# A change to a kernel

A Trainium2 kernel in raw Bass. Each change is traced through the code before it is run; then its result is given, and at the end why.

## The inputs

From the reference program:

~~~python
kernel_name = 'mk_gnn_ffn_d2_gnn_r8_52bdd5'
~~~

The reference program's inputs, by name, type and shape:

~~~text
x: float32 [6250, 256]
src: int32 [200000]
dst: int32 [200000]
edge_type_8: int32 [200000]
L0_gnn_weight: float32 [8, 256, 256]
L0_gnn_h_bias: float32 [256]
L0_gnn_loop_weight: float32 [256, 256]
L0_ffn_W_gat: float32 [256, 16]
L0_ffn_att_src: float32 [4, 4]
L0_ffn_att_dst: float32 [4, 4]
L0_ffn_b_gat: float32 [16]
L0_ffn_ln_gamma: float32 [16]
L0_ffn_ln_beta: float32 [16]
L0_ffn_W1: float32 [4, 256, 512]
L0_ffn_b1: float32 [4, 512]
L0_ffn_W2: float32 [4, 512, 256]
L0_ffn_b2: float32 [4, 256]
L0_ffn_edge_index: int32 [2, 131072]
L1_gnn_W_self: float32 [256, 256]
L1_gnn_W_neigh: float32 [256, 256]
L1_ffn_W_fx: float32 [256, 512]
L1_ffn_b_fx: float32 [512]
L1_ffn_W_x: float32 [256, 512]
L1_ffn_b_x: float32 [512]
L1_ffn_W_slice: float32 [64, 64]
L1_ffn_b_slice: float32 [64]
L1_ffn_W_q: float32 [64, 64]
L1_ffn_W_k: float32 [64, 64]
L1_ffn_W_v: float32 [64, 64]
L1_ffn_W_out: float32 [512, 256]
L1_ffn_b_out: float32 [256]
L1_ffn_temperature: float32 [1, 8, 1, 1]
~~~

## The kernel

This version passes the check below. Parts that the changes do not touch are left out, as marked.

~~~python
from contextlib import ExitStack
import concourse.bass as bass
from concourse import mybir
F32 = mybir.dt.float32
I32 = mybir.dt.int32
BF16 = mybir.dt.bfloat16
F16 = mybir.dt.float16
F32R = mybir.dt.float32r
ALU = mybir.AluOpType
ACT = mybir.ActivationFunctionType
AX_X = mybir.AxisListType.X
P = 128
D = 256
KH = D // P
N = 6250
NW = -(-N // P)
# ... lines 17 to 21 left out
GROUP = 8
BODY = 16
RING = 24
NT = -(-E // (P * BODY)) * BODY
NG = NT // GROUP
GROWS = 98
RANGED = 17
EARLY = 528
EGROUP = 4
EGROUPS = EARLY // EGROUP
# ... lines 32 to 42 left out
FLAT = 1 << LOGF
# ... lines 44 to 51 left out
HALFW = 25
# ... lines 53 to 62 left out
DLOWS = (DENSE << LOGD) // (GROUP * P)
HEADS, EXPERTS = 4, 4
HE = HEADS * EXPERTS
SRCW = HE + HEADS
# ... lines 67 to 69 left out
ACCW = D + 1
BANK = 512
# ... lines 72 to 106 left out
        self.eng, self.sem, self.n = eng, sem, 0
# ... lines 108 to 112 left out
def front(nc, b, m):
    STATED = 7
    with Phase(nc) as ctx:
        sem = lambda name: ctx.semaphore(name)
        sb = lambda name, shape, dt=F32: ctx.enter_context(nc.sbuf_tensor(name, shape, dt))
# ... lines 118 to 146 left out
        eslot = sb("c_eslot", [P, EARLY], I32)
        ediff = sb("c_ediff", [P, EARLY], I32)
        widest = sb("c_widest", [1, 2], I32)
        rows = sb("c_rows", [GROWS, 2, GROUP * P], I32)
        inside = sb("c_inside", [GROWS, 2, GROUP * P])
# ... lines 152 to 167 left out
        def _(eng):
# ... lines 169 to 175 left out
            eng.dma_start(b.esrc[:, :], m["src_cols"][:, 0:EARLY]).then_inc(columned, 16)
# ... lines 177 to 184 left out
        def _(eng):
# ... lines 186 to 188 left out
            g.did(eng.iota(b.ramp[:, :], pattern=[[1, 2 * P]], base=0, channel_multiplier=0,
# ... lines 190 to 231 left out
        def _(eng):
# ... lines 233 to 268 left out
            place = lambda x, rows: x[:, :].unsqueeze(2).broadcast_to([rows, 2, rows])
            one = lambda rows: b.ident[0:rows, 0:rows].unsqueeze(1).broadcast_to([rows, 2, rows])
# ... lines 271 to 284 left out
            p.did(eng.tensor_scalar(eslot[:, :], edsti[:, 0:EARLY], ENODES - 1, 3, ALU.bitwise_and, ALU.logical_shift_left))
            p.settled()
            p.did(eng.tensor_scalar(slot[:, :], slot[:, :], 1.0, None, ALU.add))
            p.did(eng.scalar_tensor_tensor(eslot[:, :], eslot[:, :], 1.0, etype[:, 0:EARLY], ALU.add, ALU.add))
            p.settled()
            p.did(eng.scalar_tensor_tensor(eslot[:, :], edsti[:, 0:EARLY], float(ELIMIT), eslot[:, :], ALU.is_lt, ALU.mult))
            p.did(eng.scalar_tensor_tensor(b.erow[:, :], esrc[:, :], float(RELS), etype[:, :],
                                           ALU.mult, ALU.add))
            by_group = lambda t: t.rearrange("p (g t) -> p g t", t=GROUP)
# ... lines 294 to 299 left out
            p.did(eng.tensor_reduce(widest[:, 0:1], across[0:1, 1, :, EARLY // GROUP // 2:GROWS], mybir.AxisListType.XY, ALU.max))
# ... lines 301 to 303 left out
            p.did(eng.tensor_tensor(by_early(ediff[:, :]), by_early(edsti[:, 0:EARLY]),
                                    ebasis[:, :].unsqueeze(2).broadcast_to([P, EGROUPS, EGROUP]), ALU.subtract))
            p.did(eng.tensor_tensor(by_group(b.edst[:, :]), by_group(edsti[:, :]),
                                    basis[:, :].unsqueeze(2).broadcast_to([P, NG, GROUP]), ALU.subtract))
# ... lines 308 to 316 left out
            p.did(eng.scalar_tensor_tensor(b.edst[:, 0:EARLY], ediff[:, :], float(ENODES), eslot[:, :], ALU.is_lt, ALU.mult))
            p.did(eng.scalar_tensor_tensor(b.edst[:, EARLY:NT], b.edst[:, EARLY:NT], float(P), slot[:, EARLY:NT], ALU.is_lt, ALU.mult))
# ... lines 319 to 321 left out
            p.did(eng.tensor_scalar(b.edst[:, :], b.edst[:, :], -1.0, None, ALU.add))
# ... lines 323 to 370 left out
TALLIED = GT // GROUP
# ... lines 372 to 377 left out
def relation_table(nc, b, m):
    OUTS = RELS * D // BANK + 1
    BANKS = 3
# ... lines 381 to 384 left out
    RING = 8
# ... lines 386 to 389 left out
    tiles_at = lambda n, lead: [t for t in range(EARLY * n // STEPS + lead, EARLY * (n + 1) // STEPS + lead) if 0 <= t < EARLY]
    assert FLIPPED[-1] + 12 < EARLY
    with Phase(nc) as ctx:
        sem = lambda name: ctx.semaphore(name)
        sb = lambda name, shape, dt=F32: ctx.enter_context(nc.sbuf_tensor(name, shape, dt))
        pb = lambda name: ctx.enter_context(nc.psum_tensor(name, [P, BANK], F32))
# ... lines 396 to 405 left out
        ring = sb("r_ring", [P, RING, ACCW])
        onehot = [sb(f"r_onehot{s}", [P, P]) for s in range(RING)]
# ... lines 408 to 410 left out
        product = [pb(f"r_product{c}") for c in range(BANKS)]
        sums = [pb(f"r_sums{s}") for s in range(2)]
# ... lines 413 to 426 left out
        gathered = [sem(f"r_gathered{s}") for s in range(RING)]
        parted = sem("r_parted")
        matched = [sem(f"r_matched{s}") for s in range(2)]
        summed = sem("r_summed")
# ... lines 431 to 433 left out
        table = m["table1"].rearrange("(w p) c -> w p c", p=P)
        rows = m["rows1"].rearrange("(w p) d -> w p d", p=P)
        @block.sync
        def _(eng):
# ... lines 438 to 445 left out
            eng.dma_start(m["scr_edst"], b.edst[:, :]).then_inc(kept, 16)
            for w in range(NW):
                eng.wait_ge(evacuated, (w + 1) * OUTS)
                eng.dma_start(table[w], stage[w % 2][:, :]).then_inc(stored[w % 2], 16)
# ... lines 450 to 458 left out
        def _(eng):
            eng.iota(digits[:, 0, :], pattern=[[1, P]], base=0, channel_multiplier=0).then_inc(numbered, 1)
            eng.iota(odd[:, 0:1], pattern=[[0, 1]], base=0, channel_multiplier=1).then_inc(numbered, 1)
            eng.memset(ring[:, :, D:ACCW], 1.0).then_inc(numbered, 1)
# ... lines 463 to 465 left out
            for t in range(EARLY):
                if t >= RING:
                    eng.wait_ge(summed, t - RING + 1)
                    eng.sem_inc(cleared, 1)
                eng.indirect_dma_start(ring[:, t % RING, 0:D], None, m["rows1"], bass.IndirectOffsetOnAxis(
                    ap=b.esrc[:, t:t + 1], axis=0)).then_inc(gathered[t % RING], 16)
        @block.vector
        def _(eng):
            v = Chain(eng, sorting)
            order = Sorted(v)
            def sort():
# ... lines 477 to 534 left out
                for k in range(LOGF + 1, LOGE + 1):
# ... lines 536 to 546 left out
                    for side in range(2):
                        eng.wait_ge(flipdone, 2 * across + side + 1)
                        v.did(eng.tensor_tensor(
                            into[:, side * BANK:(side + 1) * BANK].rearrange("f (b p) -> f b p", p=P),
                            flipped[side][:, :].rearrange("f (b p) -> f b p", p=P),
                            change[:, k - LOGF - 1, :].unsqueeze(1).broadcast_to([P, SIDE, P]), ALU.mult))
# ... lines 553 to 567 left out
                    for side in range(2):
                        eng.wait_ge(flipdone, 2 * back + side + 1)
                        v.did(eng.tensor_copy(into[:, side * BANK:(side + 1) * BANK], flipped[side][:, :]))
# ... lines 571 to 579 left out
            def add(g):
# ... lines 581 to 583 left out
                for side, mask in ((0, b.ewithin), (1, b.ebeyond)):
                    window = b.x[:, bass.ds(w + side, 1), :].rearrange("p a c -> p (a c)")
                    count = b.counted[:, bass.ds(w + side, 1)]
                    eng.scalar_tensor_tensor(window, sums[g % 2][:, 0:D], mask[:, g:g + 1], window,
                                             ALU.mult, ALU.add).then_inc(added, 1)
                    eng.scalar_tensor_tensor(count, sums[g % 2][:, D:ACCW], mask[:, g:g + 1], count,
# ... lines 590 to 599 left out
            for t in range(EARLY):
                if t % 2 == 0:
                    wait_if(eng, summed, t - RING + 1)
                    eng.tensor_scalar(onehot[t % RING][:, :], b.ramp[:, 0:P], b.edst[:, t:t + 1], None,
# ... lines 604 to 613 left out
        def _(eng):
# ... lines 615 to 624 left out
            def multiply(w, c):
                n = OUTS * w + c
                wait_if(eng, evacuated, n - BANKS + 1)
                for k in range(KH):
                    if c < OUTS - 1:
                        mm = eng.matmul(product[n % BANKS][:, :], xt[w % 2][:, k, :],
                                        b.weights[:, k, 2 * c:2 * c + 2, :].rearrange("p r o -> p (r o)"),
                                        start=(k == 0), stop=(k == KH - 1))
                    else:
                        mm = eng.matmul(product[n % BANKS][:, 0:D], xt[w % 2][:, k, :], b.loopw[:, k, :],
                                        start=(k == 0), stop=(k == KH - 1))
                mm.then_inc(multiplied, 1)
            def gather_sum(t):
# ... lines 638 to 641 left out
                eng.wait_ge(gathered[t % RING], 16 * (t // RING + 1))
                eng.matmul(sums[g % 2][:, 0:ACCW], onehot[t % RING][:, :], ring[:, t % RING, :],
# ... lines 644 to 665 left out
        def _(eng):
# ... lines 667 to 671 left out
            def evacuate(w, c):
# ... lines 673 to 676 left out
                if c < OUTS - 1:
                    eng.activation(stage[w % 2][:, c * BANK:(c + 1) * BANK], product[n % BANKS][:, :],
                                   ACT.Copy).then_inc(evacuated, 1)
                else:
                    eng.activation(b.acc[:, w, 0:D], product[n % BANKS][:, 0:D], ACT.Copy).then_inc(evacuated, 1)
            def match(t):
                n = t // 2
                wait_if(eng, matched[1], n - 1)
                eng.activation(away[n % 2][:, :], b.ramp[:, 0:P], ACT.Abs, bias=b.edst[:, t:t + 1], scale=-1.0).then_inc(parted, 1)
                wait_if(eng, summed, t - RING + 1)
                eng.wait_ge(parted, n + 1)
                eng.activation(onehot[t % RING][:, :], away[n % 2][:, :], ACT.Relu, bias=b.ones[:, 0:1],
                               scale=-1.0).then_inc(matched[1], 1)
            copy(0)
            for w in range(NW):
                if w + 1 < NW:
                    copy(w + 1)
                for c in range(OUTS):
                    evacuate(w, c)
                    for t in tiles_at(step_of(w, c), RING - 1):
# ... lines 697 to 708 left out
def relation_sums(nc, b, m, table):
    ONEHOTS = 12
    RING = 19
    SIGNS = 12
    LEAD = 8
    HIGHS = 3
    CAT = ACCW + 7
    SUMS = 2
    SLOTS = (3, 10)
    TILES = NT - EARLY
    GROUPS = TILES // GROUP
# ... lines 720 to 723 left out
    bias_at = [TILES // 2 + GROUP * j for j in range(RUNS)]
# ... lines 725 to 728 left out
    with Phase(nc) as ctx:
        sem = lambda name: ctx.semaphore(name)
        sb = lambda name, shape, dt=F32: ctx.enter_context(nc.sbuf_tensor(name, shape, dt))
        ring = sb("e1_ring", [P, RING, ACCW])
        onehot = [sb(f"e1_onehot{s}", [P, P]) for s in range(ONEHOTS)]
        sums = [ctx.enter_context(nc.psum_tensor(f"e1_sums{s}", [P, BANK], F32)) for s in range(SUMS)]
# ... lines 735 to 740 left out
        half = sb("d_half", [P, FLAT // 2])
        keys = [ctx.enter_context(nc.psum_tensor(f"d_keys{s}", [P, FLAT], F32)) for s in range(2)]
        digits = half[:, :].bitcast(I32).rearrange("p (n q) -> p n q", q=P)
        sign = [sb(f"k_sign{s}", [P, P], BF16) for s in range(SIGNS)]
        hot = [sb(f"k_hot{s}", [P, GROUP, NW], BF16) for s in range(HIGHS)]
# ... lines 746 to 753 left out
        high = sb("d_high", [P, DLOWS], I32)
        lowest = sb("d_lowest", [P, DENSE], I32)
        highest = sb("d_highest", [P, DENSE], I32)
        window = sb("d_window", [P, DENSE], I32)
        over = sb("d_over", [P, DENSE])
        origin = sb("d_origin", [P, DENSE])
        sides = sb("d_sides", [P, 2, DENSE])
        worst = sb("d_worst", [P, 3])
        turning = ctx.enter_context(nc.psum_tensor("e1_turning", [P, BANK], F32))
        product = ctx.enter_context(nc.psum_tensor("e1_product", [P, BANK], F32))
        signed = sem("k_signed")
        highed = sem("k_highed")
        tallied = sem("k_tallied")
        emptied = sem("k_emptied")
        flipped = sem("e1_flipped")
        laid = sem("e1_laid")
        multiplied = sem("e1_multiplied")
        merged = sem("e1_merged")
        restored = sem("e1_restored")
        offset = sem("e1_offset")
# ... lines 774 to 776 left out
        gathered = [sem(f"e1_gathered{s}") for s in range(RING)]
        matched = sem("e1_matched")
        summed = sem("e1_summed")
# ... lines 780 to 809 left out
        def _(eng):
            def pair(side, reach):
                cut = lambda x: x[:, :].rearrange("p (a o c) -> p a o c", o=2, c=reach)
                eng.activation(half[:, :].rearrange("p (a c) -> p a c", c=reach), cut(keys[side])[:, :, 1, :],
# ... lines 814 to 854 left out
            def sign_of(t):
                wait_if(eng, tallied, t - SIGNS + 1)
                eng.activation(sign[t % SIGNS][:, :], b.ramp[:, 0:P], ACT.Sign, bias=b.low[:, t:t + 1],
# ... lines 858 to 867 left out
        def _(eng):
            eng.memset(ring[:, :, D:ACCW], 1.0).then_inc(counted, 1)
            eng.iota(digits[:, 0, :], pattern=[[1, P]], base=0, channel_multiplier=0).then_inc(numbered, 1)
            eng.iota(odd[:, 0:1], pattern=[[0, 1]], base=0, channel_multiplier=1).then_inc(numbered, 1)
            for t in range(TILES):
                if t >= RING:
                    eng.wait_ge(summed, t - RING + 1)
                    eng.sem_inc(cleared, 1)
                eng.indirect_dma_start(ring[:, t % RING, 0:D], None, table, bass.IndirectOffsetOnAxis(
                    ap=b.erow[:, EARLY + t:EARLY + t + 1], axis=0)).then_inc(gathered[t % RING], 16)
        @block.vector
        def _(eng):
            v = Chain(eng, ordered)
            def compare(side, out, reach, rising):
                runs = "p (a u b o c) -> p a u b o c"
                cut = lambda x: x[:, :].rearrange(runs, u=2, b=rising, o=2, c=reach)
                above = half[:, :].rearrange("p (a u b c) -> p a u b c", u=2, b=rising, c=reach)
# ... lines 885 to 888 left out
            def rise(side, out, reach):
                cut = lambda x: x[:, :].rearrange("p (a o c) -> p a o c", o=2, c=reach)
                above = half[:, :].rearrange("p (a c) -> p a c", c=reach)
                v.did(eng.tensor_tensor(cut(out)[:, :, 0, :], cut(keys[side])[:, :, 0, :], above, ALU.min))
                v.did(eng.tensor_tensor(cut(out)[:, :, 1, :], cut(keys[side])[:, :, 0, :], above, ALU.max))
            def sort():
# ... lines 895 to 940 left out
                for k in range(LOGF + 1, LOGD + 1):
# ... lines 942 to 949 left out
                    v.did(eng.tensor_tensor(
                        keys[1][:, :].rearrange("f (b p) -> f b p", p=P),
                        keys[0][:, :].rearrange("f (b p) -> f b p", p=P),
                        change[:, k - LOGF - 1, :].unsqueeze(1).broadcast_to([P, BLOCKS, P]), ALU.mult))
# ... lines 954 to 1008 left out
                v.did(eng.tensor_scalar(first[:, :], keys[1][:, 0:BANK], float(NP - P), None, ALU.min))
                v.settled()
                v.did(eng.tensor_tensor(gap[:, :], keys[1][:, BANK:FLAT], first[:, :], ALU.subtract))
# ... lines 1012 to 1014 left out
                v.did(eng.tensor_tensor(by_group(near[:, :]), by_group(held[:, :]),
                                        first[:, :].rearrange("p (u q) -> p u q", q=P).unsqueeze(2).broadcast_to(
# ... lines 1017 to 1052 left out
                v.did(eng.tensor_tensor(spread(held), spread(target),
                                        origin[:, :].unsqueeze(1).unsqueeze(3).broadcast_to([P, BLOCKS, DENSE, DPARTS]),
# ... lines 1055 to 1067 left out
            def add(g):
                n = EARLY // GROUP + g
                w = eng.value_load(b.wbase[0:1, n:n + 1], min_val=0, max_val=NW - 1)
                eng.wait_ge(summed, (g + 1) * GROUP)
                wait_if(eng, added, adds(g))
                if joined.n:
                    joined.settled()
                for side, mask in ((0, b.within), (1, b.beyond)):
                    window = b.accs[:, bass.ds(w + side, 1), :].rearrange("p a c -> p (a c)")
                    eng.scalar_tensor_tensor(window, sums[g % SUMS][:, 0:ACCW], mask[:, n:n + 1], window,
                                             ALU.mult, ALU.add).then_inc(added, 1)
                if g < TALLIED:
                    eng.tensor_tensor(b.times[:, :], b.times[:, :], sums[g % SUMS][:, CAT:CAT + NW], ALU.add).then_inc(added, 1)
            def mark(u):
                wait_if(eng, tallied, GROUP * (u - HIGHS + 1))
                eng.tensor_tensor(hot[u % HIGHS][:, :, :], b.ramp[:, 0:NW].unsqueeze(1).broadcast_to([P, GROUP, NW]),
                                  b.high[:, GROUP * u:GROUP * (u + 1)].unsqueeze(2).broadcast_to([P, GROUP, NW]),
                                  ALU.is_equal).then_inc(highed, 1)
            def lay(c, f):
                eng.wait_ge(flipped, c * FILLS + f + 1)
                wait_if(eng, multiplied, c)
                eng.tensor_copy(turned[:, :, 2 * f * P:2 * (f + 1) * P],
                                turning[:, :].rearrange("p (k n) -> p k n", k=KH)).then_inc(laid, 1)
            def join(c, g):
                eng.wait_ge(multiplied, c + 1)
                wait_if(eng, added, adds(g))
                if joined.n:
                    joined.settled()
                joined.did(eng.tensor_tensor(b.acc[:, c, :], b.acc[:, c, :], product[:, 0:ACCW], ALU.add))
            def lift(j):
                eng.wait_ge(restored, 16)
                eng.wait_ge(offset, 16)
                eng.tensor_tensor(b.x[:, RUN * j:RUN * (j + 1), :], b.x[:, RUN * j:RUN * (j + 1), :],
                                  bias[:, :].unsqueeze(1).broadcast_to([P, RUN, D]), ALU.add).then_inc(biased, 1)
            sorting = sort()
            summing = 0
            eng.memset(b.times[:, :], 0.0).then_inc(emptied, 1)
            eng.wait_ge(emptied, 1)
            mark(0)
            for t in range(TILES):
                wait_if(eng, summed, t - ONEHOTS + 1)
                eng.tensor_scalar(onehot[t % ONEHOTS][:, :], b.ramp[:, 0:P], b.edst[:, EARLY + t:EARLY + t + 1], None,
                                  ALU.is_equal).then_inc(matched, 1)
                if t % GROUP == 2 and t // GROUP + 1 < TALLIED:
                    mark(t // GROUP + 1)
                if t % GROUP == 4 and t // GROUP >= 1:
                    add(summing)
                    summing += 1
                if t - 1 in put_at:
                    c, f = put_at[t - 1]
                    if f < FILLS:
                        lay(c, f)
# ... lines 1120 to 1133 left out
        def _(eng):
# ... lines 1135 to 1140 left out
            def spread(n):
                eng.wait_ge(asked, n + 1)
                for side in range(2):
                    mm = eng.matmul(keys[1][:, side * BANK:(side + 1) * BANK].rearrange("p (u q) -> p u q", q=P),
# ... lines 1145 to 1148 left out
            def put(c, f):
# ... lines 1150 to 1157 left out
                if f == FILLS:
                    eng.wait_ge(laid, (c + 1) * FILLS)
                    wait_if(eng, merged, c)
                    for q in range(RELS):
                        at = P - ENODES - ENODES * q
                        eng.matmul(product[:, D:ACCW], b.nodes[:, at:at + P], b.counted[:, c * RELS + q:c * RELS + q + 1],
                                   start=(q == 0), stop=(q == RELS - 1))
                for r in (2 * (f - FILLS), 2 * (f - FILLS) + 1):
                    for k in range(KH):
                        mm = eng.matmul(product[:, 0:D], turned[:, k, :].rearrange("p (n r) -> p r n", r=RELS)[:, r, :],
# ... lines 1168 to 1170 left out
            def tally(t):
                eng.wait_ge(signed, t + 1)
                eng.wait_ge(highed, t // GROUP + 1)
                eng.matmul(sums[t // GROUP % SUMS][:, CAT:CAT + NW], sign[t % SIGNS][:, :],
                           hot[t // GROUP % HIGHS][:, t % GROUP, :], start=False, stop=(t % GROUP == GROUP - 1),
                           skip_group_check=True).then_inc(tallied, 1)
            for t in range(TILES):
# ... lines 1178 to 1182 left out
                g = t // GROUP
                if t % GROUP == 0:
                    wait_if(eng, added, adds(g - SUMS + 1))
                if t % GROUP and t < GT:
                    tally(t)
                eng.wait_ge(matched, t + 1)
                eng.wait_ge(gathered[t % RING], 16 * (t // RING + 1))
                eng.matmul(sums[g % SUMS][:, 0:ACCW], onehot[t % ONEHOTS][:, :], ring[:, t % RING, :],
                           start=(t % GROUP == 0), stop=(t % GROUP == GROUP - 1)).then_inc(summed, 1)
                if t % GROUP == 0 and t < GT:
                    tally(t)
def neighbour_sums(nc, b, table, halves):
    ONEHOTS = BODY
    MARKS = 8
    TIMES = 3
    AHEAD = 8
    FROM = DENSE * DTILES
    TILES = NT - FROM
    GROUPS = DENSE * DGROUPS
    COUPLES = ((0, DENSE - 1), (1, DENSE - 2), (2, DENSE - 3), (3, DENSE - 4))
    assert DENSE == 2 * len(COUPLES)
    COUPLE = 2 * DGROUPS
    block = lambda k: COUPLES[k // COUPLE][k % 2]
# ... lines 1206 to 1212 left out
    chunks = lambda k: [(0, wide(k) * P)] if wide(k) * P <= BANK else [(0, wide(k) * P // 2), (wide(k) * P // 2, wide(k) * P // 2)]
# ... lines 1214 to 1218 left out
        groups_at[at].append(k)
    def part(n, q):
        c = next(c for c, couple in enumerate(COUPLES) if n in couple)
        q += DWINDOWS[COUPLES[c][0]] if n == COUPLES[c][1] else 0
        return total[banks[c][q // 2]][:, q % 2, :]
    def column(tile):
        return tile % BLOCKS * P + tile // BLOCKS
    with Phase(nc) as ctx:
        sem = lambda name: ctx.semaphore(name)
        sb = lambda name, shape, dt=F32: ctx.enter_context(nc.sbuf_tensor(name, shape, dt))
        ring = sb("e2_ring", [P, RING, D])
        onehot = [sb(f"e2_onehot{s}", [P, P]) for s in range(ONEHOTS)]
        rampw = sb("e2_rampw", [P, DWIDE * P], F16)
        rampr = sb("e2_rampr", [P, P], BF16)
        zeros = sb("e2_zeros", [P, BANK], BF16)
        row = [sb(f"e2_row{s}", [P, 2, P], BF16) for s in range(MARKS // 2)]
        place = [sb(f"e2_place{s}", [P, DWIDE * P], BF16) for s in range(MARKS)]
        times = [sb(f"e2_times{s}", [P, DWIDE * P], F32R) for s in range(TIMES)]
        loads = sb("e2_loads", [P, AHEAD, 2, D], F32R)
        sums = [ctx.enter_context(nc.psum_tensor(f"e2_sums{s}", [P, BANK], F32)) for s in range(2)]
        tally = [ctx.enter_context(nc.psum_tensor(f"e2_tally{s}", [P, BANK], F32)) for s in range(2)]
        total = [ctx.enter_context(nc.psum_tensor(f"e2_total{s}", [P, 2, D], F32)) for s in range(TOTALS)]
        numbered = sem("e2_numbered")
        cleared = sem("e2_cleared")
        gathered = [sem(f"e2_gathered{s}") for s in range(RING)]
        matched = sem("e2_matched")
        summed = sem("e2_summed")
# ... lines 1246 to 1254 left out
        def _(eng):
            for g in range(GROUPS):
# ... lines 1257 to 1260 left out
                eng.dma_start(loads[:, g % AHEAD, :, :].rearrange("p n d -> p (n d)").bitcast(F32),
                              halves[bass.ds(low, P), :]).then_inc(fetched[g % AHEAD], 16)
# ... lines 1263 to 1273 left out
        @block_ctx.gpsimd
        def _(eng):
            eng.iota(rampw[:, :], pattern=[[1, DWIDE * P]], base=0, channel_multiplier=0,
                     allow_small_or_imprecise_dtypes=True).then_inc(numbered, 1)
            eng.iota(rampr[:, :], pattern=[[1, P]], base=0, channel_multiplier=0,
                     allow_small_or_imprecise_dtypes=True).then_inc(numbered, 1)
            eng.memset(zeros[:, :], 0.0).then_inc(numbered, 1)
            for t in range(TILES):
                if t >= RING:
                    eng.wait_ge(summed, t - RING + 1)
                    eng.sem_inc(cleared, 1)
                eng.indirect_dma_start(ring[:, t % RING, :], None, table, bass.IndirectOffsetOnAxis(
                    ap=b.esrc[:, FROM + t:FROM + t + 1], axis=0)).then_inc(gathered[t % RING], 16)
        @block_ctx.vector
        def _(eng):
            a, k = Chain(eng, added), Chain(eng, taken)
            def add(g):
                w = eng.value_load(b.wbase[0:1, FROM // GROUP + g:FROM // GROUP + g + 1], min_val=0, max_val=NW - 1)
                eng.wait_ge(summed, (g + 1) * GROUP)
                if a.n:
                    a.settled()
                if k.n:
                    k.settled()
                for side, mask in ((0, b.within), (1, b.beyond)):
                    window = b.accs[:, bass.ds(w + side, 1), 0:D].rearrange("p a c -> p (a c)")
                    a.did(eng.scalar_tensor_tensor(window, sums[g % 2][:, 0:D], mask[:, FROM // GROUP + g:FROM // GROUP + g + 1],
# ... lines 1300 to 1309 left out
            def take(n, c):
# ... lines 1311 to 1316 left out
                for side, q in ((0, 0), (1, DWINDOWS[n])):
                    window = b.accs[:, bass.ds(w + q, 1), 0:D].rearrange("p a c -> p (a c)")
                    k.did(eng.scalar_tensor_tensor(window, part(n, 0), b.dsides[:, side, n:n + 1], window, ALU.mult, ALU.add))
                for q in range(1, DWINDOWS[n]):
                    window = b.accs[:, bass.ds(w + q, 1), 0:D].rearrange("p a c -> p (a c)")
                    k.did(eng.tensor_tensor(window, window, part(n, q), ALU.add))
            eng.wait_ge(numbered, 3)
            for t in range(TILES):
                wait_if(eng, summed, t - ONEHOTS + 1)
                eng.tensor_scalar(onehot[t % ONEHOTS][:, :], b.ramp[:, 0:P], b.edst[:, FROM + t:FROM + t + 1], None,
# ... lines 1327 to 1332 left out
                if t % GROUP == 4 and t // GROUP >= 1:
                    add(t // GROUP - 1)
            add(TILES // GROUP - 1)
# ... lines 1336 to 1340 left out
        def _(eng):
# ... lines 1342 to 1350 left out
            def inner(g):
# ... lines 1352 to 1359 left out
                for q in range(DWINDOWS[n]):
                    for half in range(2):
                        mm = eng.matmul(part(n, q), times[g % TIMES][:, q * P:(q + 1) * P],
                                        loads[:, g % AHEAD, half, :], start=False, stop=False, skip_group_check=True)
                mm.then_inc(spread, 1)
            eng.wait_ge(numbered, 3)
            for t in range(TILES):
                s, g8 = t % RING, t // GROUP
                if t % GROUP == 0:
                    wait_if(eng, added, 2 * (g8 - 1))
                eng.wait_ge(matched, t + 1)
                eng.wait_ge(gathered[s], 16 * (t // RING + 1))
                eng.matmul(sums[g8 % 2][:, 0:D], onehot[t % ONEHOTS][:, :], ring[:, s, :],
                           start=(t % GROUP == 0), stop=(t % GROUP == GROUP - 1)).then_inc(summed, 1)
                for g in groups_at[t]:
                    outer(g)
                    if g > 1:
                        inner(g - 2)
                    if g == GROUPS - 1:
                        inner(g - 1)
                        inner(g)
def far_edges(nc, b, table, rows, use, reach, targets):
    with Phase(nc) as ctx:
        sem = lambda name: ctx.semaphore(name)
        sb = lambda name, shape, dt=F32: ctx.enter_context(nc.sbuf_tensor(name, shape, dt))
# ... lines 1385 to 1390 left out
        onehot = sb(f"{use}_onehot", [P, P])
        sums = ctx.enter_context(nc.psum_tensor(f"{use}_sums", [P, BANK], F32))
# ... lines 1393 to 1398 left out
        summed = sem(f"{use}_summed")
# ... lines 1400 to 1404 left out
        def _(eng):
            far = eng.value_load(reach[0:1, 0:1], min_val=-NP, max_val=NP)
            eng.memset(got[:, D:ACCW], 1.0).then_inc(counted, 1)
            with eng.If(far > P - 1):
                eng.dma_start(edsti[:, :], targets).then_inc(brought, 16)
                with eng.Fori(0, NT) as t:
                    eng.wait_ge(indexed, t + 1)
                    eng.sem_inc(cleared, 1)
                    eng.indirect_dma_start(got[:, 0:D], None, table, bass.IndirectOffsetOnAxis(
# ... lines 1414 to 1416 left out
        def _(eng):
            far = eng.value_load(reach[0:1, 0:1], min_val=-NP, max_val=NP)
            with eng.If(far > P - 1):
                eng.wait_ge(brought, 16)
                eng.sem_inc(added, 1)
                with eng.Fori(0, NT) as t:
                    eng.wait_ge(summed, t * NW + 1)
                    eng.tensor_copy(index[:, :], rows[:, bass.ds(t, 1)]).then_inc(indexed, 1)
                    eng.tensor_scalar(beyond[:, :], b.edst[:, bass.ds(t, 1)], 0.0, -float(NP + NOWHERE),
                                      ALU.is_ge, ALU.mult).then_inc(prepared, 1)
                    eng.wait_ge(prepared, t * 2 + 1)
                    eng.tensor_tensor(basis[:, :], beyond[:, :], edsti[:, bass.ds(t, 1)],
                                      ALU.add).then_inc(prepared, 1)
                    stand(eng, prepared, t * 2 + 2, passed)
                    with eng.Fori(0, NW) as w:
                        eng.wait_ge(added, t * NW + w + 1)
                        eng.tensor_tensor(shifted[:, :], basis[:, :], b.wstart[:, bass.ds(w, 1)],
                                          ALU.subtract).then_inc(matched, 1)
                        eng.wait_ge(matched, (t * NW + w) * 2 + 1)
                        eng.tensor_scalar(onehot[:, :], b.ramp[:, 0:P], shifted[:, 0:1], None,
                                          ALU.is_equal).then_inc(matched, 1)
                        eng.wait_ge(summed, t * NW + w + 2)
                        eng.tensor_tensor(b.acc[:, w, :], b.acc[:, w, :], sums[:, 0:ACCW],
# ... lines 1440 to 1443 left out
        def _(eng):
# ... lines 1445 to 1447 left out
            with eng.If(far > P - 1):
                eng.sem_inc(summed, 1)
                with eng.Fori(0, NT) as t:
                    eng.wait_ge(gathered, 16 * (t + 1))
                    eng.sem_inc(cleared, 1)
                    with eng.Fori(0, NW) as w:
                        eng.wait_ge(matched, (t * NW + w) * 2 + 2)
                        eng.matmul(sums[:, 0:ACCW], onehot[:, :], got[:, :], start=True,
                                   stop=True).then_inc(summed, 1)
                eng.sem_inc(cleared, 1)
def attention_inputs(nc, b, m, a):
# ... lines 1459 to 1468 left out
    with Phase(nc) as ctx:
        sem = lambda name: ctx.semaphore(name)
        sb = lambda name, shape, dt=F32: ctx.enter_context(nc.sbuf_tensor(name, shape, dt))
# ... lines 1472 to 1515 left out
        counted = ctx.enter_context(nc.psum_tensor("i_counted", [P, BANK], F32))
        crossed = [ctx.enter_context(nc.psum_tensor(f"i_crossed{s}", [P, BANK], F32)) for s in range(2)]
        turned = [ctx.enter_context(nc.psum_tensor(f"g_turned{s}", [P, BANK], F32)) for s in range(WAYS)]
        product = [ctx.enter_context(nc.psum_tensor(f"g_product{s}", [P, BANK], F32)) for s in range(2)]
        halves = [(0, BANK // HE), (BANK // HE, NW)]
        numbered = sem("i_numbered")
        chained = sem("i_chained")
        summed = sem("i_summed")
# ... lines 1524 to 1551 left out
        emptied = sem("g_emptied")
# ... lines 1553 to 1575 left out
        def _(eng):
# ... lines 1577 to 1580 left out
            eng.memset(a.extra[:, :, :], 0.0).then_inc(emptied, 1)
            eng.wait_ge(bounded, 1)
            eng.indirect_dma_start(edge[:, :], None, b.sorted, bass.IndirectOffsetOnAxis(
                ap=whole[:, 0:1], axis=0)).then_inc(edged, 16)
            eng.wait_ge(tiled, 1)
            for g in range(GROUND):
                eng.indirect_dma_start(keys[:, g, :], None, anywhere, bass.IndirectOffsetOnAxis(
                    ap=tile[:, g:g + 1], axis=0)).then_inc(gathered, 16)
            eng.wait_ge(numbered, 3)
            eng.wait_ge(emptied, 1)
        @block.vector
        def _(eng):
# ... lines 1593 to 1640 left out
            step(eng.tensor_tensor(below[:, :, :], b.lasts[:, :].unsqueeze(1).broadcast_to([P, NW, FLAT // P]),
                                   bound[:, :].bitcast(F32).unsqueeze(2).broadcast_to([P, NW, FLAT // P]), ALU.is_lt))
# ... lines 1643 to 1674 left out
            step(eng.tensor_tensor(passed[:, :, :], item[:, :].unsqueeze(2).broadcast_to([P, GROUND, NW]),
                                   start[:, :].unsqueeze(1).broadcast_to([P, GROUND, NW]), ALU.is_ge))
            v.did(eng.tensor_reduce(window[:, :], passed[:, :, :], AX_X, ALU.add))
            step(eng.tensor_tensor(weighed[:, :, :], passed[:, :, :], excess[:, :].unsqueeze(1).broadcast_to([P, GROUND, NW]), ALU.mult))
# ... lines 1679 to 1697 left out
            step(eng.scalar_tensor_tensor(word[:, :, :].bitcast(F32), window[:, :].unsqueeze(2).broadcast_to([P, GROUND, P]), float(-P),
# ... lines 1699 to 1702 left out
            for q in range(CHUNKS):
# ... lines 1704 to 1706 left out
                eng.tensor_copy(a.edst[:, low:high], crossed[1][:, 0:high - low]).then_inc(laiddown, 1)
            eng.wait_ge(laiddown, 2 * CHUNKS)
            step(eng.scalar_tensor_tensor(a.near[:, :], spread[:, :], float(-P), a.edst[:, :], ALU.mult, ALU.add))
            def collect(half):
                low, high = halves[half]
                eng.wait_ge(multiplied, high)
                eng.tensor_copy(a.rows[:, low:high, 0:HE], product[half][:, 0:(high - low) * HE].rearrange(
# ... lines 1714 to 1719 left out
            for side, out in ((0, a.rows[:, :, HE:SRCW]), (1, a.drows[:, :, 0:HEADS])):
                g.did(eng.tensor_tensor(weighted[:, :, :], a.rows[:, :, 0:HE],
                                        att[:, side, :].unsqueeze(1).broadcast_to([P, NW, HE]), ALU.mult))
# ... lines 1723 to 1743 left out
            g.did(eng.tensor_copy(a.peak[:, :, :], upper[:, :].unsqueeze(1).broadcast_to([P, NW, HEADS])))
# ... lines 1745 to 1751 left out
        def _(eng):
# ... lines 1753 to 1768 left out
            for w in range(NW):
                if w + AHEAD < NW:
                    turn(w + AHEAD)
                half = 0 if w < halves[0][1] else 1
                at = (w - halves[half][0]) * HE
                eng.wait_ge(copied, w + 1)
                for k in range(KH):
                    mm = eng.matmul(product[half][:, at:at + HE], b.xt[:, k, w * P:(w + 1) * P], wgat[:, k, :],
# ... lines 1777 to 1825 left out
def far_peaks(nc, b, a):
    with Phase(nc) as ctx:
        sem = lambda name: ctx.semaphore(name)
        sb = lambda name, shape, dt=F32: ctx.enter_context(nc.sbuf_tensor(name, shape, dt))
# ... lines 1830 to 1851 left out
        only = sb("q_only", [P, NW, HEADS])
        widened = sem("q_widened")
        spread = [ctx.enter_context(nc.psum_tensor(f"q_spread{s}", [P, BANK], F32)) for s in range(2)]
# ... lines 1855 to 1859 left out
        summed = sem("q_summed")
# ... lines 1861 to 1880 left out
        def _(eng):
            wide = eng.value_load(a.wide[0:1, 0:1], min_val=0, max_val=1)
            eng.memset(values[:, :, HE:SRCW], 0.0).then_inc(numbered, 1)
            with eng.If(wide > 0):
# ... lines 1885 to 1887 left out
                with eng.Fori(0, GITEMS) as t:
                    eng.wait_ge(indexed, t + 1)
                    eng.sem_inc(cleared, 1)
                    eng.indirect_dma_start(got[:, :], None, a.source_rows, bass.IndirectOffsetOnAxis(
# ... lines 1892 to 1896 left out
                with eng.Fori(0, REST) as t:
                    eng.wait_ge(chosen, 2 * t + 2)
                    eng.sem_inc(cleared, 1)
                    eng.indirect_dma_start(got[:, :], None, a.source_rows, bass.IndirectOffsetOnAxis(
                        ap=index[:, 0:1], axis=0)).then_inc(fetched, 16)
                    eng.indirect_dma_start(tgot[:, :], None, a.target_rows, bass.IndirectOffsetOnAxis(
# ... lines 1903 to 1906 left out
        def _(eng):
            wide = eng.value_load(a.wide[0:1, 0:1], min_val=0, max_val=1)
            eng.wait_ge(numbered, 1)
            with eng.If(wide > 0):
# ... lines 1911 to 1913 left out
                with eng.Fori(0, GITEMS) as t:
                    eng.tensor_copy(index[:, :], a.esrc[:, bass.ds(t, 1)]).then_inc(indexed, 1)
                    eng.tensor_copy(target[:, :], a.edst[:, bass.ds(t, 1)]).then_inc(started, 1)
# ... lines 1917 to 1926 left out
                    with eng.Fori(0, NW) as w:
                        n = (t * NW + w) * STEPS
                        eng.tensor_scalar(match[:, :], across[:, HEADS, :], node[:, bass.ds(w, 1)], None,
# ... lines 1930 to 1937 left out
                        eng.tensor_tensor(masked[:, :, :], masked[:, :, :],
                                          floor[:, :].unsqueeze(1).broadcast_to([P, HEADS, P]),
# ... lines 1940 to 1954 left out
                p.did(eng.tensor_tensor(only[:, :, :], only[:, :, :], nowhere[:, :].unsqueeze(2).broadcast_to([P, NW, HEADS]), ALU.add))
# ... lines 1956 to 1963 left out
                with eng.Fori(0, REST) as t:
                    eng.tensor_copy(index[:, :], a.esrc[:, bass.ds(t + MAIN, 1)]).then_inc(chosen, 1)
                    eng.tensor_scalar(tindex[:, :], a.edst[:, bass.ds(t + MAIN, 1)], float(NP - 1), None,
                                      ALU.min).then_inc(chosen, 1)
                    eng.wait_ge(fetched, 32 * t + 32)
                    eng.tensor_copy(values[:, bass.ds(t, 1), :].rearrange("p a c -> p (a c)"), got[:, :]).then_inc(brought, 1)
                    eng.tensor_copy(points[:, bass.ds(t, 1), :].rearrange("p a c -> p (a c)"), tgot[:, :]).then_inc(brought, 1)
# ... lines 1971 to 1977 left out
                f.did(eng.tensor_tensor(effective[:, :], above[:, :], a.edst[:, MAIN:GITEMS], ALU.add))
# ... lines 1979 to 1988 left out
                f.did(eng.tensor_tensor(by_head(values[:, :, 0:HE]), by_head(values[:, :, 0:HE]),
                                        logit.unsqueeze(3).broadcast_to([P, REST, HEADS, EXPERTS]), ALU.mult))
# ... lines 1991 to 1994 left out
                with eng.Fori(0, REST) as t:
                    eng.wait_ge(added, t * NW + 1)
                    eng.tensor_copy(current[:, :], values[:, bass.ds(t, 1), :].rearrange("p a c -> p (a c)")).then_inc(current_at, 1)
                    eng.tensor_copy(target[:, :], effective[:, bass.ds(t, 1)]).then_inc(current_at, 1)
                    stand(eng, current_at, 2 * t + 2, passed)
                    with eng.Fori(0, NW) as w:
                        eng.tensor_tensor(shifted[:, :], target[:, :], b.wstart[:, bass.ds(w, 1)],
                                          ALU.subtract).then_inc(placed, 1)
                        eng.wait_ge(placed, (t * NW + w) * 2 + 1)
                        eng.tensor_scalar(match[:, :], b.ramp[:, 0:P], shifted[:, 0:1], None,
# ... lines 2005 to 2031 left out
def attention_rows(nc, b, a):
    with Phase(nc) as ctx:
# ... lines 2034 to 2038 left out
        def _(eng):
# ... lines 2040 to 2043 left out
            parts = [a.parts[:, h * 2 * BANK:h * 2 * BANK + HALFW * 2 * SRCW].rearrange("p (w c) -> p w c", c=2 * SRCW) for h in range(2)]
# ... lines 2045 to 2048 left out
            halves = lambda x: (x[:, 0:HALFW, :], x[:, HALFW:NW, :])
            part = lambda n: [q[:, 0:r, n * DSTW:(n + 1) * DSTW] for q, r in zip(parts, (HALFW, NW - HALFW))]
            for out, row in zip(part(0), halves(a.drows)):
                v.did(eng.tensor_copy(out, row))
            v.settled()
            for out, row, first in zip(halves(rest), halves(a.drows), part(0)):
                v.did(eng.tensor_tensor(out, row, first, ALU.subtract))
            v.settled()
            for out, row in zip(part(1), halves(rest)):
                v.did(eng.tensor_copy(out, row))
            v.settled()
            for out, row, second in zip(part(2), halves(rest), part(1)):
# ... lines 2061 to 2065 left out
def attention_edges(nc, b, m, a):
# ... lines 2067 to 2072 left out
    with Phase(nc) as ctx:
        sem = lambda name: ctx.semaphore(name)
        sb = lambda name, shape, dt=F32: ctx.enter_context(nc.sbuf_tensor(name, shape, dt))
# ... lines 2076 to 2081 left out
        ramp = sb("t_ramp", [P, P], BF16)
# ... lines 2083 to 2102 left out
        picked = [ctx.enter_context(nc.psum_tensor(f"t_picked{s}", [P, BANK], F32)) for s in range(2)]
        loaded = [sem(f"t_loaded{e}") for e in range(EXPERTS)]
        offset = sem("t_offset")
        emptied = sem("t_emptied")
# ... lines 2107 to 2124 left out
        summed = sem("t_summed")
# ... lines 2126 to 2133 left out
        def _(eng):
            def lay(t, s):
                wait_if(eng, matched, t - 1)
                eng.dma_start(near[s][:, :, :], a.near_rows[bass.ds(TURN * t, TURN), :].rearrange("(a t) e -> a t e", a=1)
                              .broadcast_to([P, TURN, P])).then_inc(spread[s], 16)
            def store(u):
                w, e = pair_of(u), u % EXPERTS
                eng.wait_ge(biased, u + 1)
                rows = a.first[e, bass.ds(w * P, PAIR), :].rearrange("(w p) d -> p w d", p=P)
# ... lines 2143 to 2166 left out
        def _(eng):
            def body(t, s, units):
# ... lines 2169 to 2176 left out
                for q in range(TURN):
                    eng.indirect_dma_start(source[s][:, q, :], None, a.source_rows, bass.IndirectOffsetOnAxis(
# ... lines 2179 to 2207 left out
        def _(eng):
            def copy(t, s):
                eng.tensor_copy(index[s][:, :], a.esrc[:, bass.ds(TURN * t, TURN)]).then_inc(indexed, 1)
# ... lines 2211 to 2215 left out
            def put(t, s):
                wait_if(eng, summed, t - 1)
                for q in range(TURN):
                    eng.tensor_scalar(place[s][:, q, :], ramp[:, :], a.near[:, bass.ds(TURN * t + q, 1)], None,
# ... lines 2220 to 2245 left out
            def split(t, s):
                eng.wait_ge(weighed, 2 * t + 2)
                factor = whole[:, :, HE:SRCW].unsqueeze(3).broadcast_to([P, TURN, HEADS, EXPERTS])
# ... lines 2249 to 2255 left out
            def bias(u):
# ... lines 2257 to 2260 left out
                eng.tensor_tensor(stage[s][:, :, :], out[s][:, :, :], b2[:, e, :].unsqueeze(1).broadcast_to([P, 2, D]),
# ... lines 2262 to 2274 left out
            def repeat():
                f = Chain(eng, repeated)
                f.did(eng.tensor_tensor(given[:, :, :], a.drows[:, :, 0:HEADS],
                                        a.last[:, HE:SRCW].unsqueeze(1).broadcast_to([P, NW, HEADS]), ALU.add))
# ... lines 2279 to 2285 left out
                f.did(eng.tensor_tensor(given[:, :, :], power[:, :, :], a.count[:, :].unsqueeze(2).broadcast_to([P, NW, HEADS]), ALU.mult))
                f.settled()
                f.did(eng.tensor_tensor(several[:, :, :, :], given[:, :, :].unsqueeze(3).broadcast_to([P, NW, HEADS, EXPERTS]),
# ... lines 2289 to 2295 left out
            eng.memset(place[1][:, 0:BANK // P, :], 0.0).then_inc(emptied, 1)
            eng.tensor_copy(ramp[:, :], b.ramp[:, 0:P]).then_inc(emptied, 1)
            eng.wait_ge(emptied, 2)
# ... lines 2299 to 2310 left out
        def _(eng):
# ... lines 2312 to 2372 left out
            eng.wait_ge(emptied, 2)
# ... lines 2374 to 2379 left out
def gates(nc, b, m, a):
    with Phase(nc) as ctx:
        sb = lambda name, shape, dt=F32: ctx.enter_context(nc.sbuf_tensor(name, shape, dt))
        sem = lambda name: ctx.semaphore(name)
        own = sb("s_own", [P, 3, NW, HEADS])
        sums = sb("s_sums", [P, NW, SRCW])
# ... lines 2386 to 2475 left out
def blend(nc, b, a):
    SLOTS = FETCHED
    BANKS = 4
# ... lines 2479 to 2484 left out
        summed = ctx.semaphore("m_summed")
# ... lines 2486 to 2540 left out
def sparse_table(nc, b, m):
# ... lines 2542 to 2552 left out
    with Phase(nc) as ctx:
        sem = lambda name: ctx.semaphore(name)
        sb = lambda name, shape, dt=F32: ctx.enter_context(nc.sbuf_tensor(name, shape, dt))
# ... lines 2556 to 2571 left out
        product = [ctx.enter_context(nc.psum_tensor(f"n_product{s}", [P, BANK], F32)) for s in range(2)]
# ... lines 2573 to 2593 left out
        table = m["table2"].rearrange("(w p) d -> w p d", p=P)
        halves = m["table3"].rearrange("(w p) (n d) -> w p n d", p=P, n=2)
        @block.sync
        def _(eng):
# ... lines 2598 to 2600 left out
            eng.dma_start(b.edst[:, :], m["scr_edst"]).then_inc(brought, 16)
# ... lines 2602 to 2607 left out
            def body(few):
                for w, q in few:
                    eng.wait_ge(chosen, w + 1)
                    eng.dma_start(table[w], sparse[q][:, :]).then_inc(stored[q], 16)
                    eng.wait_ge(headed, w + 1)
                    eng.wait_ge(parted, w + 1)
                    eng.dma_start(halves[w], split[q][:, :, :]).then_inc(stored[q], 16)
# ... lines 2615 to 2757 left out
def attention_phase(nc, b, m):
    with Phase(nc) as ctx:
        sb = lambda name, shape, dt=F32: ctx.enter_context(nc.sbuf_tensor(name, shape, dt))
# ... lines 2761 to 2772 left out
        with ExitStack() as edges:
# ... lines 2774 to 2786 left out
            a.sums = edges.enter_context(nc.psum_tensor("gsums", [P, 2 * BANK], F32))
# ... lines 2788 to 2796 left out
        sb = lambda name, shape: ctx.enter_context(nc.sbuf_tensor(name, shape, F32))
# ... lines 2798 to 2887 left out
def slice_tokens(nc, b, f):
    XNS = 4
    with Phase(nc) as ctx:
        sem = lambda name: ctx.semaphore(name)
        sb = lambda name, shape: ctx.enter_context(nc.sbuf_tensor(name, shape, F32))
        pb = lambda name: ctx.enter_context(nc.psum_tensor(name, [P, BANK], F32))
# ... lines 2894 to 2916 left out
        summed = sem("k_summed")
# ... lines 2918 to 3012 left out
def slice_attention(nc, b, f):
    with Phase(nc) as ctx:
        sem = lambda name: ctx.semaphore(name)
        sb = lambda name, shape: ctx.enter_context(nc.sbuf_tensor(name, shape, F32))
        pb = lambda name: ctx.enter_context(nc.psum_tensor(name, [P, BANK], F32))
# ... lines 3018 to 3029 left out
        bank = [pb(f"j_bank{s}") for s in range(4)]
# ... lines 3031 to 3131 left out
def slice_output(nc, b, m, f):
    BANKS = 4
    with Phase(nc) as ctx:
        sem = lambda name: ctx.semaphore(name)
        product = [ctx.enter_context(nc.psum_tensor(f"o_product{s}", [P, BANK], F32)) for s in range(BANKS)]
# ... lines 3137 to 3149 left out
        def _(eng):
            for w in range(NW):
                eng.wait_ge(multiplied, w + 1)
                eng.tensor_tensor(b.x[:, w, :], b.x[:, w, :], product[w % BANKS][:, 0:D], ALU.add).then_inc(added, 1)
# ... lines 3154 to 3163 left out
        sb = lambda name, shape: ctx.enter_context(nc.sbuf_tensor(name, shape, F32))
# ... lines 3165 to 3184 left out
def build(nc, m):
    table1 = nc.dram_tensor("table1", [NP, RELS * D], F32).ap()
    m["table1"] = table1
    m["table2"] = nc.dram_tensor("table2", [NP, D], F32).ap()
    m["table3"] = nc.dram_tensor("table3", [NP, 2 * D], F32).ap()
# ... lines 3190 to 3199 left out
    with ExitStack() as ctx:
        sb = lambda name, shape, dt=F32: ctx.enter_context(nc.sbuf_tensor(name, shape, dt))
# ... lines 3202 to 3205 left out
        b.ramp = sb("ramp", [P, 2 * P])
# ... lines 3207 to 3212 left out
        with ExitStack() as inner:
# ... lines 3214 to 3226 left out
            edges = lambda scope, n: scope.enter_context(nc.sbuf_tensor(f"edst{n}", [P, NT], F32))
# ... lines 3228 to 3303 left out
~~~

## The check

Each version is built for the chip and then run in the instruction-level simulator with its race detector on. The run must end, and the outputs must be finite and agree with the reference within bounds. A version can fail by a data race, a semaphore race, a deadlock, NaN or inf, wrong values, a read of memory that it has not written, or a refusal by the build. The simulator fills memory that was never written with NaN and refuses most reads of bytes that still belong to an earlier tile.

## Change 1, to the kernel above

~~~diff
--- before.py
+++ after.py
@@ -761,6 +761,7 @@
         worst = sb("d_worst", [P, 3])
         turning = ctx.enter_context(nc.psum_tensor("e1_turning", [P, BANK], F32))
         product = ctx.enter_context(nc.psum_tensor("e1_product", [P, BANK], F32))
+        ramp = product[:, BANK - P:BANK]
         signed = sem("k_signed")
         highed = sem("k_highed")
         tallied = sem("k_tallied")
@@ -1080,7 +1081,7 @@
                     eng.tensor_tensor(b.times[:, :], b.times[:, :], sums[g % SUMS][:, CAT:CAT + NW], ALU.add).then_inc(added, 1)
             def mark(u):
                 wait_if(eng, tallied, GROUP * (u - HIGHS + 1))
-                eng.tensor_tensor(hot[u % HIGHS][:, :, :], b.ramp[:, 0:NW].unsqueeze(1).broadcast_to([P, GROUP, NW]),
+                eng.tensor_tensor(hot[u % HIGHS][:, :, :], ramp[:, 0:NW].unsqueeze(1).broadcast_to([P, GROUP, NW]),
                                   b.high[:, GROUP * u:GROUP * (u + 1)].unsqueeze(2).broadcast_to([P, GROUP, NW]),
                                   ALU.is_equal).then_inc(highed, 1)
             def lay(c, f):
@@ -1102,11 +1103,12 @@
             sorting = sort()
             summing = 0
             eng.memset(b.times[:, :], 0.0).then_inc(emptied, 1)
-            eng.wait_ge(emptied, 1)
+            eng.tensor_copy(ramp[:, :], b.ramp[:, 0:P]).then_inc(emptied, 1)
+            eng.wait_ge(emptied, 2)
             mark(0)
             for t in range(TILES):
                 wait_if(eng, summed, t - ONEHOTS + 1)
-                eng.tensor_scalar(onehot[t % ONEHOTS][:, :], b.ramp[:, 0:P], b.edst[:, EARLY + t:EARLY + t + 1], None,
+                eng.tensor_scalar(onehot[t % ONEHOTS][:, :], ramp[:, :], b.edst[:, EARLY + t:EARLY + t + 1], None,
                                   ALU.is_equal).then_inc(matched, 1)
                 if t % GROUP == 2 and t // GROUP + 1 < TALLIED:
                     mark(t // GROUP + 1)
~~~

### Trace

1. The diff, in order.
   - `ramp = product[:, BANK - P:BANK]` names columns 384 to 511 of the PSUM tensor `e1_product`, a `[P, BANK]` fp32 tensor, so one 2 KiB bank.
   - `mark(u)` takes `ramp[:, 0:NW]` (columns 384 to 432) in place of `b.ramp`.
   - Before the loop, a `tensor_copy` fills `ramp` from `b.ramp[:, 0:P]` and increments `emptied`; the wait goes from 1 to 2.
   - Each one-hot `tensor_scalar` of the loop reads `ramp[:, :]`, with `b.edst` still the pointer scalar.

2. Shapes and legality. N is 6250, so NW is 49, and `ramp[:, 0:NW]` fits in 128 columns. The copy is fp32 from SBUF to PSUM, and VectorE may write 4-byte types there. The changed `tensor_tensor` has one PSUM tensor input, `ramp`, and one in SBUF, `b.high`; the limit is one. The changed `tensor_scalar` has one PSUM tensor input and an SBUF scalar. No tensor is allocated. These operands are legal.

3. Is `ramp` written before its first read? The engine issues `eng.memset(b.times[:, :], 0.0).then_inc(emptied, 1)`, then the copy with its own increment, then `eng.wait_ge(emptied, 2)`, then `mark(0)`. Two requires both completions, so `mark(0)` and tile 0 see all 128 columns written. Initialization closes. Whether a left-out line also uses `emptied` cannot be told from the printed lines.

4. Do later matmuls overwrite those bytes? The printed writes in `put` are `product[:, D:ACCW]`, column 256, and `product[:, 0:D]`, columns 0 to 255. Columns 384 to 511 are disjoint. The Trainium skill's PSUM page says a starting matmul clears the written bits of its whole bank region and not the data. The ramp values should therefore survive each `start=True`, and a value fault or NaN from overwriting is not shown.

5. Does the shared bank bring an access conflict? In the previous code VectorE's printed access to this bank is in `join`: `eng.wait_ge(multiplied, c + 1)` precedes the read of `product[:, 0:ACCW]`. On the other side `put` has `wait_if(eng, merged, c)` before the chunk's first product matmul. That handshake keeps TensorE out while `join` reads, and `join` out while TensorE writes. The new reads of `ramp` take part in neither wait.

6. First trips. At t = 0 to 11 the one-hot read waits for nothing, because `wait_if(eng, summed, t - 11)` has no positive target. At t = 12 it waits for `summed` 1. The wait before a one-hot therefore bounds VectorE to 12 slots ahead of the sums; it says nothing of a `put` that TensorE issues after the sum waited for.

7. A middle trip. Take tile t and a `put(c, FILLS)`. TensorE waits `laid` to reach `(c + 1) * FILLS`, then `merged` for the earlier chunks, and issues its counting and relation matmuls into `product`. VectorE has already passed `lay` for that chunk; its next instructions include one-hots that wait only on older `summed` values, already reached. Both engines may then be in the product bank: TensorE writing columns 0 to 256, VectorE reading columns 384 to 511, on all 128 partitions.

8. Could a wait elsewhere order them? TensorE's `eng.wait_ge(matched, t + 1)` orders one-hot t before matmul t, but VectorE can be reading for a later tile. `join` waits for `multiplied`, but one-hots stand between `lay` and `join`. The exact `put_at` positions are left out, yet printed code spreads them over the tile loop and has `lay` reached inside it. No printed wait ties a one-hot to the finish of a product matmul.

9. Do disjoint columns make it safe? The PSUM page says a TensorE write and a VectorE read in one bank and quadrant at once collide even at disjoint columns, and must be guarded by bank and quadrant. Both accesses cover all four quadrants. Step 4's disjointness protects the data but not the access.

10. `mark` and the last trip. `mark` waits only `tallied`, so its read has the same exposure. Late one-hots do too while product chunks remain. No cyclic wait is added: the `emptied` increments come from the same VectorE queue without a new dependency.

11. Weighing. Initialization, legality and data survival hold. The finding is the unordered same-bank access of steps 7 to 9, recurring across chunks. The forecast is a PSUM bank conflict, a data race; what could spare it is a detector that compares bytes only.

Verdict before the run: it fails with a data race (chance of passing: 29 in 100).

### Result

The version failed with a data race.

~~~text
PsumBankConflict: PSUM bank conflict (core 0): PE WRITE(e1_product) and the earlier DVE READ(e1_product) both use PSUM bank 7, partitions 0-31, and nothing orders them: the earlier instruction is DVE instruction #1377 and engine PE is only synchronized with DVE instructions through #1375.
Prior Instruction I-21599 : DVE TensorScalarPtr wait:S[e1_summed]>=6 out=[dt.float32@e1_onehot5_set:[[128, 128], [1, 128]]] in=[dt.float32@e1_product_set+384:[[512, 128], [1, 128]], dt.float32@edst1_set+545:[[1568, 128], [1, 1]]] op0=AluOpType.is_equal reverse0=False op1=AluOpType.bypass reverse1=False apply_transpose=False is_tensor_scalar_addr=False is_scalar_tensor_tensor=False is_tensor_tensor_scan=False negate_second_output=False  update:S[e1_matched]++1
Current Instruction I-28607 :  PE Matmult wait:S[e1_laid]>=4 out=[dt.float32@e1_product_set+256:[[512, 128], [1, 1]]] in=[dt.float32@counted_set:[[49, 128], [1, 1]], dt.float32@nodes_set+112:[[240, 128], [1, 128]]] start_tensor_calc=True stop_tensor_calc=False tile_size=(128, 128) tile_position=(0, 0) 
~~~

## Why change 1 failed

Another version passed the same check. Against the failing version (the hunks that bear on the fault; 4 others are left out):

~~~diff
--- before.py
+++ after.py
@@ -761,7 +761,6 @@
         worst = sb("d_worst", [P, 3])
         turning = ctx.enter_context(nc.psum_tensor("e1_turning", [P, BANK], F32))
         product = ctx.enter_context(nc.psum_tensor("e1_product", [P, BANK], F32))
-        ramp = product[:, BANK - P:BANK]
         signed = sem("k_signed")
         highed = sem("k_highed")
         tallied = sem("k_tallied")
@@ -1081,7 +1080,7 @@
                     eng.tensor_tensor(b.times[:, :], b.times[:, :], sums[g % SUMS][:, CAT:CAT + NW], ALU.add).then_inc(added, 1)
             def mark(u):
                 wait_if(eng, tallied, GROUP * (u - HIGHS + 1))
-                eng.tensor_tensor(hot[u % HIGHS][:, :, :], ramp[:, 0:NW].unsqueeze(1).broadcast_to([P, GROUP, NW]),
+                eng.tensor_tensor(hot[u % HIGHS][:, :, :], b.ramp[:, 0:NW].unsqueeze(1).broadcast_to([P, GROUP, NW]),
                                   b.high[:, GROUP * u:GROUP * (u + 1)].unsqueeze(2).broadcast_to([P, GROUP, NW]),
                                   ALU.is_equal).then_inc(highed, 1)
             def lay(c, f):
@@ -1103,12 +1102,11 @@
             sorting = sort()
             summing = 0
             eng.memset(b.times[:, :], 0.0).then_inc(emptied, 1)
-            eng.tensor_copy(ramp[:, :], b.ramp[:, 0:P]).then_inc(emptied, 1)
-            eng.wait_ge(emptied, 2)
+            eng.wait_ge(emptied, 1)
             mark(0)
             for t in range(TILES):
                 wait_if(eng, summed, t - ONEHOTS + 1)
-                eng.tensor_scalar(onehot[t % ONEHOTS][:, :], ramp[:, :], b.edst[:, EARLY + t:EARLY + t + 1], None,
+                eng.tensor_scalar(onehot[t % ONEHOTS][:, :], b.ramp[:, 0:P], b.edst[:, EARLY + t:EARLY + t + 1], None,
                                   ALU.is_equal).then_inc(matched, 1)
                 if t % GROUP == 2 and t // GROUP + 1 < TALLIED:
                     mark(t // GROUP + 1)
~~~

`ramp = product[:, BANK - P:BANK]` puts the ramp in columns 384 to 511 of the one-bank tensor into which `put` matmuls, and every one-hot `tensor_scalar` reads it there. The message names I-21599. Its `edst1` offset is 545 = 528 + 17, so t = 17, slot 17 % 12 = 5, and its wait is `summed` >= 17 - 12 + 1 = 6.

The PE instruction, I-28607, is `put`'s first counting matmul for c = 0, q = 0: it writes column 256 and reads `counted` at offset 0. Its own wait is `laid` >= 4; the message has PE synchronized with DVE only through #1375, and the read is #1377. `wait_if(eng, merged, c)` guards against `join`'s read, and `eng.wait_ge(matched, t + 1)` covers only the one-hots of tiles PE has already reached, so no printed wait holds that matmul for the one-hots VectorE reads further ahead, such as t = 17.

The rule is the Trainium skill's PSUM page: two engines on one bank and quadrant collide even at disjoint columns. The message applies it to bank 7, partitions 0-31.

The repair deletes the alias and its copy, and makes `mark` and the one-hot read `b.ramp` in SBUF, with `emptied` back to 1. That cures the conflict, because those reads leave PSUM. On a chip overlapping accesses raise `PSUM_COLLISION`, with mostly wrong data for the reader; whether these two meet in time there was not run.

The trace in hindsight. The forecast was right. Steps 7 to 9 decided it: VectorE reading `ramp` while TensorE writes `product`, no wait between them, and disjoint columns no defence. No step misleads the verdict, but the last sentence of step 8 is too broad taken alone: `join`'s wait for `multiplied` does hold the one-hots after it on the VectorE queue behind that chunk's product matmuls, and the gap is the one-hots between `lay` and `join`. The message settles the doubt in step 11 about a checker that compares bytes only: column 256 and columns 384 to 511 were still reported. It also supplies a pair for step 7, t = 17 against chunk 0. Steps 7 and 8 leaned on the left-out `put_at`, and step 5 on the unseen increment of `merged`. The exposure of `mark` in step 10 was not named by the message, and the passing version does not have it, since it reads `b.ramp`.

To carry over. When a constant is moved into spare columns of a PSUM bank that TensorE writes, check that each VectorE read of it is ordered with each matmul into that bank and quadrant, whatever the columns.
